# A change to a kernel

A Trainium2 kernel in raw Bass. Each change is traced through the code before it is run; then its result is given, and at the end why.

## The inputs

The reference program's inputs, by name, type and shape:

~~~text
x: float32 [32, 128, 32, 32]
L0_conv_gamma: float32 [128]
L0_conv_beta: float32 [128]
L0_conv_w_in: float32 [256, 128]
L0_conv_b_in: float32 [256]
L0_conv_w_ih: float32 [512, 256]
L0_conv_b_ih: float32 [512]
L0_conv_w_hh: float32 [512, 512]
L0_conv_b_hh: float32 [512]
L0_conv_w_out: float32 [128, 512]
L0_conv_b_out: float32 [128]
L1_attn_Wq: float32 [128, 128]
L1_attn_bq: float32 [128]
L1_attn_Wk: float32 [128, 128]
L1_attn_bk: float32 [128]
L1_attn_Wv: float32 [128, 128]
L1_attn_bv: float32 [128]
L1_attn_Wo: float32 [128, 128]
L1_attn_bo: float32 [128]
L1_attn_Ws: float32 [128, 1]
L1_attn_bs: float32 [1]
L1_ffn_gate_w: float32 [64, 128]
L1_ffn_gate_b: float32 [64]
L1_ffn_weight1: float32 [64, 129, 512]
L1_ffn_weight2: float32 [64, 513, 128]
~~~

## The kernel

This version passes the check below. Parts that the changes do not touch are left out, as marked.

~~~python
from contextlib import ExitStack
import concourse.bass as bass
from concourse import mybir
from concourse.alu_op_type import AluOpType as ALU
F32 = mybir.dt.float32
F16 = mybir.dt.float16
I32 = mybir.dt.int32
ACT = mybir.ActivationFunctionType
AX_X = mybir.AxisListType.X
B, C, L = 32, 128, 1024
GROUPS = 32
RIN, RH = 256, 512
KI, KH = RIN // 128, RH // 128
T = 8
NBLK = L // T
E, H, TOPK = 64, 512, 8
KE = H // 128
Q = 128
NQ = L // Q
WINDOW, STRIDE, FIRST = 128, 64, 4
NG = FIRST + L // STRIDE - 1
W_TOP = 2.0 ** 14
H_SCALE = 2.0 ** 12
NEG = -1.0e30
DECAY = 0.9048374180359595
SCALE = 1.0 / C ** 0.5
ACT_ID = ACT.Identity
class Chain:
    def __init__(self, eng, sem, base=0):
        self.eng, self.sem, self.base, self.n = eng, sem, base, 0
    def step(self, ins):
        self.n += 1
        ins.then_inc(self.sem, 1)
        self.eng.wait_ge(self.sem, self.base + self.n)
class Store:
    def __init__(self, nc, ctx):
        self.nc, self.ctx = nc, ctx
    def sb(self, name, shape, dt=F32):
        t = self.ctx.enter_context(self.nc.sbuf_tensor(name, shape, dt))
        return t
    def ps(self, name, shape, dt=F32):
        return self.ctx.enter_context(self.nc.psum_tensor(name, shape, dt))
    def sem(self, name):
        return self.ctx.enter_context(self.nc.semaphore(name))
def load_and_norm(nc, d, x_sb, scale_cb, shift_cb):
    NLOAD = 8
    PER = B // NLOAD
    with ExitStack() as ctx:
        st = Store(nc, ctx)
# ... lines 50 to 74 left out
        with nc.Block() as block:
            @block.sync
            def _(sp):
                sp.dma_start(group_mean[:], d["c_group_mean"]).then_inc(params_loaded, 16)
                sp.dma_start(gamma[:], d["L0_conv_gamma"]).then_inc(params_loaded, 16)
                sp.dma_start(beta[:], d["L0_conv_beta"]).then_inc(params_loaded, 16)
                for i in range(NLOAD):
                    sp.dma_start(x_sb[:, i * PER:(i + 1) * PER, :],
                                 xd[i * PER:(i + 1) * PER].rearrange("b c l -> c b l")).then_inc(x_loaded[i], 16)
            @block.tensor
            def _(pe):
                pe.wait_ge(params_loaded, 48)
                pe.wait_ge(moments_ready, 2)
                nc.tensor.matmul(ps_gn[:].rearrange("p a b -> p (a b)"), group_mean[:],
                                 moments[:].rearrange("p a b -> p (a b)")).then_inc(group_ready, 1)
            @block.gpsimd
            def _(pool):
                nc.gpsimd.memset(half_neg[:], -0.5).then_inc(pow_ready, 1)
                pool.wait_ge(pow_ready, 1)
                pool.wait_ge(var_ready, 1)
                nc.gpsimd.tensor_tensor(gr[:], t2[:], half_neg[:], ALU.pow).then_inc(rstd_ready, 1)
                pool.wait_ge(var_ready, 2)
                nc.gpsimd.tensor_tensor(bn[:, 3:4], bn[:, 2:3], half_neg[:, 0:1], ALU.pow).then_inc(rstd_ready, 1)
            @block.vector
            def _(dve):
# ... lines 100 to 131 left out
                ch.step(v.tensor_reduce(bn[:, 4:5], e2[:], AX_X, ALU.add))
                v.tensor_scalar(bn[:, 2:3], bn[:, 4:5], 1.0 / B, 1e-5, ALU.mult, ALU.add).then_inc(var_ready, 1)
                dve.wait_ge(rstd_ready, 2)
                dve.wait_ge(params_loaded, 48)
# ... lines 136 to 140 left out
def rnn_layer(nc, d, x_sb, scale_cb, shift_cb, ln_r, ln_mr, spikes):
    with ExitStack() as ctx:
        st = Store(nc, ctx)
        w_in = st.sb("w_in", [C, RIN])
        w_ih = st.sb("w_ih", [128, KI, RH])
        xg_all = st.sb("xg_all", [128, 2, T, KH, B])
        w_hh = xg_all[:].rearrange("p a t k b -> p (a t k b)").rearrange("p (k m) -> p k m", k=KH)
        w_out = st.sb("w_out", [128, KH, C])
        b_in = st.sb("b_in", [128, KI])
        b_ih = st.sb("b_ih", [128, KH])
        b_hh = st.sb("b_hh", [128, KH])
        b_g = st.sb("b_g", [128, KH])
        b_out = st.sb("b_out", [C, 1])
        stat_w = st.sb("stat_w", [C, 2, 32])
        ws = st.sb("ws", [C, 1])
        bs = st.sb("bs", [B, 1])
        mean_w = st.sb("mean_w", [C, C])
        w_abs = st.sb("w_abs", [128, 4])
        w_scale = st.sb("w_scale", [128, 2])
        w_hi = st.sb("w_hi", [128, KH, RH], F16)
        w_lo = st.sb("w_lo", [128, KH, RH], F16)
        h_hi = [st.sb(f"h_hi{p}", [128, KH, T, B], F16) for p in range(2)]
        h_lo = [st.sb(f"h_lo{p}", [128, KH, T, B], F16) for p in range(2)]
        h = [st.sb(f"h{p}", [128, KH, T, B]) for p in range(2)]
        xg = [xg_all[:, p] for p in range(2)]
        pre = [[st.sb(f"pre{s}{i}", [128, 2, B]) for i in range(2)] for s in "ab"]
        xn = st.sb("xn", [C, T, B])
        xn_s = st.sb("xn_s", [C, T, B])
        tz = st.sb("tz", [128, KI, T * B])
        inp = st.sb("inp", [128, KI, T * B])
        y = [st.sb(f"y{p}", [C, T, B]) for p in range(2)]
        ysq = st.sb("ysq", [C, T, B])
        rows = st.sb("rows", [96, B, T])
        sm = st.sb("sm", [B, 3, T])
# ... lines 175 to 180 left out
        ps_h = [[st.ps(f"ps_h{s}{i}", [128, 512]) for i in range(2)] for s in "ab"]
        ps_xg = [st.ps(f"ps_xg{i}", [128, 2, T * B]) for i in range(2)]
        ps_z = st.ps("ps_z", [128, KI, T * B])
        ps_y = st.ps("ps_y", [128, 512])
        loaded = st.sem("rnn_loaded")
        setup = st.sem("rnn_setup")
        mean_ready = st.sem("mean_ready")
        psum_ready = [st.sem(f"psum_ready_{s}") for s in "ab"]
        pre_ready = [st.sem(f"pre_ready_{s}") for s in "ab"]
        h_ready = [st.sem(f"h_ready_{s}") for s in "ab"]
        hi_ready = [st.sem(f"hi_ready_{s}") for s in "ab"]
        lo_ready = [st.sem(f"lo_ready_{s}") for s in "ab"]
        w_step = st.sem("w_step")
        w_max = st.sem("w_max")
# ... lines 195 to 199 left out
        tz_ready = st.sem("tz_ready")
        inp_ready = st.sem("inp_ready")
        xgp_ready = st.sem("xgp_ready")
        xg_ready = st.sem("xg_ready")
        yp_ready = st.sem("yp_ready")
        y_ready = st.sem("y_ready")
        ysq_ready = st.sem("ysq_ready")
        y_stored = st.sem("y_stored")
        stp_ready = st.sem("stp_ready")
# ... lines 209 to 212 left out
        lif_step = st.sem("lif_step")
        spk_ready = st.sem("spk_ready")
        NLOADS = 11
        SETUP = 8
        def tokens(g):
            return x_sb[:, :, bass.ds(g * T, T)].rearrange("c b l -> c l b")
        with nc.Block() as block:
            @block.sync
            def _(sp):
                for dst, name in ((w_in, "L0_conv_w_in"), (w_ih, "L0_conv_w_ih"),
                                  (w_out, "L0_conv_w_out"), (b_in, "L0_conv_b_in"), (b_ih, "L0_conv_b_ih"),
                                  (b_hh, "L0_conv_b_hh"), (b_out, "L0_conv_b_out"), (ws, "L1_attn_Ws"),
                                  (mean_w, "c_mean")):
                    sp.dma_start(dst[:], d[name]).then_inc(loaded, 16)
                sp.dma_start(w_hh, d["L0_conv_w_hh"]).then_inc(loaded, 16)
                sp.dma_start(bs[:], d["L1_attn_bs"].partition_broadcast(B)).then_inc(loaded, 16)
                def move(g):
                    sp.wait_ge(rows_ready, g + 1)
                    if not isinstance(g, int) or g > 0:
# ... lines 232 to 236 left out
                with sp.Fori(1, NBLK) as g:
                    move(g)
                sp.wait_ge(rows_moved, 48 * NBLK)
            def pe_inproj(pe, g):
                pe.wait_ge(xn_ready, g + 1)
                if not isinstance(g, int) or g > 0:
                    pe.wait_ge(inp_ready, g)
                for m in range(KI):
                    last = nc.tensor.matmul(ps_z[:, m, :], w_in[:, m * 128:(m + 1) * 128],
                                            xn[:].rearrange("c t b -> c (t b)"), start=(m == 0), stop=True,
                                            skip_group_check=True)
                last.then_inc(z_ready, 1)
            def pe_xgate(pe, g, m):
                if m == 0:
                    pe.wait_ge(inp_ready, g + 1)
                if m % 2 == 0 and (not isinstance(g, int) or g > 0):
                    pe.wait_ge(xg_ready, 2 * g - 1 + m // 2)
# ... lines 254 to 257 left out
                if m % 2 == 1:
                    last.then_inc(xgp_ready, 1)
            def pe_yproj(pe, g, p, half):
                if half == 0 and (not isinstance(g, int) or g > 0):
                    pe.wait_ge(rows_ready, g)
                pe.wait_ge(h_ready[half], (g + 1) * T)
                for k in (0, 1) if half == 0 else (2, 3):
                    last = nc.tensor.matmul(ps_y[:, 0:T * B], w_out[:, k, :],
                                            h[p][:, k].rearrange("q t b -> q (t b)"), start=(k == 0),
                                            stop=(k == KH - 1), skip_group_check=True)
                if half == 1:
                    last.then_inc(yp_ready, 1)
            def pe_stats(pe, g, p):
                pe.wait_ge(y_ready, g + 1)
                for i in range(2):
                    nc.tensor.matmul(ps_y[32 * i:32 * i + 32, 0:T * B], stat_w[:, i, :],
                                     y[p][:].rearrange("c t b -> c (t b)"), start=True, stop=True)
                pe.wait_ge(ysq_ready, g + 1)
                nc.tensor.matmul(ps_y[64:96, 0:T * B], stat_w[:, 0, :], ysq[:].rearrange("c t b -> c (t b)"),
                                 start=True, stop=True).then_inc(stp_ready, 1)
            def pe_block(pe, g, p, ahead1=True, ahead2=True, behind=True):
                for s in range(T):
                    i = s % 2
                    q, r = (p, s - 1) if s else (1 - p, T - 1)
                    def mm(half, ks, w, hx, first=False, last=False):
                        for k in ks:
                            for m in (2 * half, 2 * half + 1):
                                ins = nc.tensor.matmul(ps_h[half][i][:, (m % 2) * B:(m % 2 + 1) * B],
                                                       w[:, k, m * 128:(m + 1) * 128], hx[q][:, k, r, :],
                                                       start=(first and k == 0 and m % 2 == 0), stop=last,
                                                       skip_group_check=True)
                        if last:
                            ins.then_inc(psum_ready[half], 1)
                    pe.wait_ge(hi_ready[0], g * T + s + 1)
                    for half in range(2):
                        mm(half, (0, 1), w_hi, h_hi, first=True)
                        mm(half, (0, 1), w_lo, h_hi)
                    pe.wait_ge(lo_ready[0], g * T + s + 1)
                    for half in range(2):
                        mm(half, (0, 1), w_hi, h_lo)
                    pe.wait_ge(hi_ready[1], g * T + s + 1)
                    mm(0, (2, 3), w_hi, h_hi)
                    mm(0, (2, 3), w_lo, h_hi)
                    pe.wait_ge(lo_ready[1], g * T + s + 1)
                    mm(0, (2, 3), w_hi, h_lo, last=True)
                    mm(1, (2, 3), w_hi, h_hi)
                    mm(1, (2, 3), w_lo, h_hi)
                    mm(1, (2, 3), w_hi, h_lo, last=True)
                    if s < 4 and ahead1:
                        pe_xgate(pe, g + 1, s)
                    if s in (4, 5) and behind:
                        pe_yproj(pe, g - 1, 1 - p, s - 4)
                    if s == 6 and ahead2:
                        pe_inproj(pe, g + 2)
                    if s == 7 and behind:
                        pe_stats(pe, g - 1, 1 - p)
            def act_z(act, g):
                act.wait_ge(z_ready, g + 1)
                if not isinstance(g, int) or g > 0:
                    act.wait_ge(inp_ready, g)
                for m in range(KI):
                    last = nc.scalar.activation(tz[:, m, :], ps_z[:, m, :], ACT.Tanh, bias=b_in[:, m:m + 1])
                last.then_inc(tz_ready, 1)
            def act_xg(act, g, p, half):
                act.wait_ge(xgp_ready, 2 * g + half + 1)
                for m in (2 * half, 2 * half + 1):
                    last = nc.scalar.activation(xg[p][:, :, m, :],
                                                ps_xg[half][:, m % 2, :].rearrange("q (t b) -> q t b", b=B),
                                                ACT_ID, bias=b_g[:, m:m + 1])
                last.then_inc(xg_ready, 1)
            def act_rows(act, g):
                act.wait_ge(stp_ready, g + 1)
                if not isinstance(g, int) or g > 0:
                    act.wait_ge(rows_moved, 48 * g)
                nc.scalar.copy(rows[:].rearrange("q b t -> q t b"),
                               ps_y[0:96, 0:T * B].rearrange("q (t b) -> q t b", b=B)).then_inc(rows_ready, 1)
            def act_block(act, g, p, ahead1=True, ahead2=True, behind2=True):
                for s in range(T):
                    for half in range(2):
                        act.wait_ge(pre_ready[half], g * T + s + 1)
                        nc.scalar.activation(h[p][:, 2 * half:2 * half + 2, s, :], pre[half][s % 2][:], ACT.Tanh
                                             ).then_inc(h_ready[half], 1)
                    if s == 0 and behind2:
                        act_rows(act, g - 2)
                    if s in (1, 3) and ahead1:
                        act_xg(act, g + 1, 1 - p, s // 2)
                    if s == 6 and ahead2:
                        act_z(act, g + 2)
            def dve_inp(dve, g):
                dve.wait_ge(tz_ready, g + 1)
                if not isinstance(g, int) or g > 0:
                    dve.wait_ge(xgp_ready, 2 * g)
                for m in range(KI):
                    last = nc.vector.scalar_tensor_tensor(inp[:, m, :], ps_z[:, m, :], b_in[:, m:m + 1],
                                                          tz[:, m, :], ALU.add, ALU.subtract)
                last.then_inc(inp_ready, 1)
            def dve_y(dve, g, p, free=True):
                dve.wait_ge(yp_ready, g + 1)
                if free:
                    dve.wait_ge(y_stored, g - 1)
                nc.vector.scalar_tensor_tensor(y[p][:], ps_y[:, 0:T * B].rearrange("c (t b) -> c t b", b=B),
                                               b_out[:, 0:1], tokens(g), ALU.add, ALU.add).then_inc(y_ready, 1)
            def dve_var(dve, g):
                dve.wait_ge(rows_moved, 48 * g + 48)
                ch = Chain(dve, var_step, g * 2)
                ch.step(nc.vector.tensor_tensor(ln_t[:, 0, :], sm[:, 0, :], sm[:, 0, :], ALU.mult))
                ch.step(nc.vector.tensor_tensor(ln_t[:, 1, :], sm[:, 2, :], ln_t[:, 0, :], ALU.subtract))
                nc.vector.tensor_scalar(ln_t[:, 2, :], ln_t[:, 1, :], 0.0, 1e-5, ALU.max, ALU.add
                                        ).then_inc(sm_ready, 1)
            def dve_lif(dve, g, p, s):
                if s == 0:
                    dve.wait_ge(cur_ready, g + 1)
# ... lines 370 to 375 left out
                    nc.vector.tensor_scalar(spikes[:, bass.ds(g * T, T)], memp[:], 1.0, None, ALU.is_ge
                                            ).then_inc(spk_ready, 1)
                    dve.wait_ge(spk_ready, g + 1)
            def dve_block(dve, g, p, ahead2=True, behind=True, behind2=True, behind3=True):
                dve.wait_ge(xg_ready, 2 * g + 2)
                for s in range(T):
                    for half in range(2):
                        dve.wait_ge(psum_ready[half], g * T + s + 1)
                        nc.vector.scalar_tensor_tensor(
                            pre[half][s % 2][:].rearrange("q m b -> q (m b)"), ps_h[half][s % 2][:, 0:2 * B],
                            w_scale[:, 1:2], xg[p][:, s, 2 * half:2 * half + 2, :].rearrange("q m b -> q (m b)"),
                            ALU.mult, ALU.add).then_inc(pre_ready[half], 1)
                    for half in range(2):
                        ks = slice(2 * half, 2 * half + 2)
                        dve.wait_ge(h_ready[half], g * T + s + 1)
                        nc.vector.tensor_scalar(h_hi[p][:, ks, s, :], h[p][:, ks, s, :], H_SCALE, None, ALU.mult
                                                ).then_inc(hi_ready[half], 1)
                        dve.wait_ge(hi_ready[half], g * T + s + 2)
                        nc.vector.scalar_tensor_tensor(h_lo[p][:, ks, s, :], h[p][:, ks, s, :], H_SCALE,
                                                       h_hi[p][:, ks, s, :], ALU.mult, ALU.subtract
                                                       ).then_inc(lo_ready[half], 1)
                    if s == 4 and behind2:
                        dve_var(dve, g - 2)
                    if s == 5 and behind:
                        dve_y(dve, g - 1, 1 - p, behind3)
                    if behind3:
                        dve_lif(dve, g - 3, 1 - p, s)
                    if s == 7 and ahead2:
                        dve_inp(dve, g + 2)
            def pool_xn(pool, g):
                if not isinstance(g, int) or g > 0:
                    pool.wait_ge(z_ready, g)
                nc.gpsimd.tensor_tensor(xn_s[:], tokens(g), scale_cb[:].unsqueeze(1).to_broadcast([C, T, B]),
                                        ALU.mult).then_inc(xn_step, 1)
                pool.wait_ge(xn_step, g + 1)
                nc.gpsimd.tensor_tensor(xn[:], xn_s[:], shift_cb[:].unsqueeze(1).to_broadcast([C, T, B]),
                                        ALU.add).then_inc(xn_ready, 1)
            def pool_y(pool, g, p):
                pool.wait_ge(y_ready, g + 1)
                if not isinstance(g, int) or g > 0:
                    pool.wait_ge(stp_ready, g)
                nc.gpsimd.tensor_tensor(ysq[:], y[p][:], y[p][:], ALU.mult).then_inc(ysq_ready, 1)
                nc.gpsimd.tensor_copy(tokens(g), y[p][:]).then_inc(y_stored, 1)
            def pool_ln(pool, g, p, free=True):
                pool.wait_ge(sm_ready, g + 1)
                mean, dot = sm[:, 0, :], sm[:, 1, :]
# ... lines 422 to 428 left out
                    pool.wait_ge(spk_ready, g - 1)
                nc.gpsimd.tensor_tensor(cur[p][:], ln_t[:, 4, :], bs[:, 0:1].to_broadcast([B, T]), ALU.add
                                        ).then_inc(cur_ready, 1)
            def pool_block(pool, g, p, ahead2=True, behind=True, behind2=True, behind3=True):
                if behind2:
                    pool_ln(pool, g - 2, p, behind3)
                if ahead2:
                    pool_xn(pool, g + 2)
                if behind:
                    pool_y(pool, g - 1, 1 - p)
            FRONT, TAIL = 4, 2
            def run(eng, one):
                for g in range(FRONT):
                    one(eng, g, g % 2)
                with eng.Fori(0, (NBLK - FRONT - TAIL) // 2) as it:
                    for q in range(2):
                        one(eng, it * 2 + (FRONT + q), q)
                for g in range(NBLK - TAIL, NBLK):
                    one(eng, g, g % 2)
            def near(g, lo=0, hi=NBLK):
                return not isinstance(g, int) or lo <= g < hi
            @block.tensor
            def _(pe):
                pe.wait_ge(loaded, 16 * NLOADS)
                nc.tensor.matmul(ps_y[:, 0:1], mean_w[:], ws[:]).then_inc(mean_ready, 1)
                pe.wait_ge(setup, SETUP)
                pe_inproj(pe, 0)
                for m in range(KH):
                    pe_xgate(pe, 0, m)
                pe_inproj(pe, 1)
                run(pe, lambda e, g, p: pe_block(e, g, p, near(g + 1), near(g + 2), near(g - 1)))
                pe_yproj(pe, NBLK - 1, 1, 0)
                pe_yproj(pe, NBLK - 1, 1, 1)
                pe_stats(pe, NBLK - 1, 1)
            @block.scalar
            def _(act):
                act.wait_ge(loaded, 16 * NLOADS)
                act.wait_ge(setup, SETUP)
                act_z(act, 0)
                act_xg(act, 0, 0, 0)
                act_xg(act, 0, 0, 1)
                act_z(act, 1)
                run(act, lambda e, g, p: act_block(e, g, p, near(g + 1), near(g + 2), near(g - 2)))
                act_rows(act, NBLK - 2)
                act_rows(act, NBLK - 1)
            @block.vector
            def _(dve):
                v = nc.vector
                dve.wait_ge(loaded, 16 * NLOADS)
                v.tensor_reduce(w_abs[:, 0:1], w_hh.rearrange("p k m -> p (k m)"), AX_X, ALU.max,
                                apply_absolute_value=True).then_inc(w_max, 1)
                v.memset(mem[:], 0.0).then_inc(setup, 1)
                v.memset(half_neg[:], -0.5).then_inc(setup, 1)
                v.memset(one8[:], 1.0).then_inc(setup, 1)
                v.tensor_tensor(b_g[:], b_ih[:], b_hh[:], ALU.add).then_inc(setup, 1)
                for half in range(2):
                    ks = slice(2 * half, 2 * half + 2)
                    v.memset(h_hi[1][:, ks, T - 1, :], 0.0).then_inc(hi_ready[half], 1)
                    v.memset(h_lo[1][:, ks, T - 1, :], 0.0).then_inc(lo_ready[half], 1)
                dve.wait_ge(w_max, 2)
                ch = Chain(dve, w_step)
                ch.step(v.tensor_scalar(w_abs[:, 2:3], w_abs[:, 1:2], 1e-30, None, ALU.max))
                ch.step(v.tensor_scalar(w_abs[:, 3:4].bitcast(I32), w_abs[:, 2:3].bitcast(I32), 0x7F800000, None,
                                        ALU.bitwise_and))
                ch.step(v.reciprocal(w_abs[:, 2:3], w_abs[:, 3:4]))
                ch.step(v.tensor_scalar(w_scale[:, 0:1], w_abs[:, 2:3], W_TOP, None, ALU.mult))
                v.tensor_scalar(w_scale[:, 1:2], w_abs[:, 3:4], 1.0 / (W_TOP * H_SCALE), None, ALU.mult
                                ).then_inc(setup, 1)
                ch.step(v.tensor_scalar(w_hi[:], w_hh, w_scale[:, 0:1], None, ALU.mult))
                v.scalar_tensor_tensor(w_lo[:], w_hh, w_scale[:, 0:1], w_hi[:], ALU.mult, ALU.subtract
                                       ).then_inc(setup, 1)
                dve.wait_ge(mean_ready, 1)
                ch.step(v.tensor_tensor(w_abs[:, 2:3], ws[:], ps_y[:, 0:1], ALU.subtract))
                v.memset(stat_w[:, 0, :], 1.0 / C).then_inc(setup, 1)
                v.tensor_copy(stat_w[:, 1, :], w_abs[:, 2:3].to_broadcast([C, 32])).then_inc(setup, 1)
                dve.wait_ge(setup, SETUP)
                dve_inp(dve, 0)
                dve_inp(dve, 1)
                run(dve, lambda e, g, p: dve_block(e, g, p, near(g + 2), near(g - 1), near(g - 2), near(g - 3)))
                dve_y(dve, NBLK - 1, 1)
                dve_var(dve, NBLK - 2)
                for s in range(T):
                    dve_lif(dve, NBLK - 3, 1, s)
                dve_var(dve, NBLK - 1)
                for g in (NBLK - 2, NBLK - 1):
                    for s in range(T):
                        dve_lif(dve, g, g % 2, s)
            @block.gpsimd
            def _(pool):
                pool.wait_ge(w_max, 1)
                nc.gpsimd.partition_all_reduce(w_abs[:, 1:2], w_abs[:, 0:1], 128, bass.bass_isa.ReduceOp.max
                                               ).then_inc(w_max, 1)
                pool.wait_ge(setup, SETUP)
                pool.wait_ge(loaded, 16 * NLOADS)
                pool_xn(pool, 0)
                pool_xn(pool, 1)
                run(pool, lambda e, g, p: pool_block(e, g, p, near(g + 2), near(g - 1), near(g - 2), near(g - 3)))
                pool_ln(pool, NBLK - 2, 0)
                pool_y(pool, NBLK - 1, 1)
                pool_ln(pool, NBLK - 1, 1)
def after(g, n=1):
    return not isinstance(g, int) or g >= n
def apart(eng, sem):
    eng.sem_inc(sem, 1)
# ... lines 533 to 542 left out
        st = Store(nc, ctx)
# ... lines 544 to 553 left out
        loaded = st.sem("mask_loaded")
        ready = st.sem("mask_inputs_ready")
        counted = st.sem("counted")
        step = st.sem("mask_step")
# ... lines 558 to 560 left out
            def _(sp):
                for dst, name in ((tri, "c_tri"), (wv_t, "L1_attn_Wv"), (wo, "L1_attn_Wo"), (bv, "L1_attn_bv")):
                    sp.dma_start(dst[:], d[name]).then_inc(loaded, 16)
                sp.dma_start(d["s_ln"][0], ln_r[:]).then_inc(saved, 16)
                sp.dma_start(d["s_ln"][1], ln_mr[:]).then_inc(saved, 16)
                sp.wait_ge(saved, 32)
            @block.tensor
            def _(pe):
                pe.wait_ge(ready, 1)
                for h in range(2):
                    last = nc.tensor.matmul(ps_n[:, h, :], ones[:], spikes[:, h * 512:(h + 1) * 512])
                last.then_inc(counted, 1)
                pe.wait_ge(loaded, 64)
                nc.tensor.matmul(ps_w[:, 0, 0:C], wv_t[:], wo[:])
                pe.wait_ge(ready, 2)
                nc.tensor.matmul(ps_w[:, 1, 0:C], bv_cols[:], wo[:]).then_inc(counted, 1)
# ... lines 577 to 599 left out
def attention(nc, d, x_sb, mask, wvo, bvo):
    NK = 2 * Q + NG
    LAG_T, LAG_V = 2, 3
    with ExitStack() as ctx:
        st = Store(nc, ctx)
# ... lines 605 to 622 left out
        loaded = st.sem("attn_loaded")
# ... lines 624 to 877 left out
def route(nc, d, x_sb, pooled):
    NP = B // 2
    GONE = -3.0e38
    with ExitStack() as ctx:
        st = Store(nc, ctx)
# ... lines 883 to 905 left out
        loaded = st.sem("route_loaded")
# ... lines 907 to 1136 left out
def experts(nc, d, pooled):
    G = 4
    NGRP = E // G
    with ExitStack() as ctx:
        st = Store(nc, ctx)
# ... lines 1142 to 1154 left out
        loaded = st.sem("experts_loaded")
# ... lines 1156 to 1220 left out
            def _(pool):
                def one(g, half, p):
                    if after(g, 2):
                        pool.wait_ge(h_done, g - 1)
                    apart(pool, waits_apart)
                    nc.gpsimd.tensor_copy(xe[p][:], pooled[:, bass.ds(g * G, G), :]).then_inc(xe_ready, 1)
                pipelined(pool, NGRP, 2, 0, one)
# ... lines 1228 to 1255 left out
def combine(nc, d, x_sb, out):
    NP = B // 2
    with ExitStack() as ctx:
        st = Store(nc, ctx)
# ... lines 1260 to 1268 left out
            def _(act):
                def one(j, half, jp):
                    if after(j, 2):
                        act.wait_ge(mm_done, 4 * j - 4)
                    act.dma_start(wn[jp][:], d["s_wn"][bass.ds(j, 1)].rearrange("j e l -> (j e) l")
                                  ).then_inc(in_loaded[jp], 16)
                    act.dma_start(oe[jp][:], d["s_oe"][bass.ds(j * 2, 2)].rearrange("b e o -> (b e) o")
                                  ).then_inc(in_loaded[jp], 16)
                pipelined(act, NP, 2, 0, one)
# ... lines 1278 to 1290 left out
            def _(dve):
                def one(j, half, jp):
                    for q in range(2):
                        for h in range(2):
                            k = 2 * q + h
                            dve.wait_ge(mm_done, 4 * j + k + 1)
                            xs = x_sb[:, bass.ds(j * 2 + q, 1), h * 512:(h + 1) * 512].rearrange("c b l -> c (b l)")
                            nc.vector.tensor_tensor(xs, ps[4 * jp + k][:], xs, ALU.add).then_inc(added, 1)
                pipelined(dve, NP, 2, 0, one)
            @block.sync
            def _(sp):
                with sp.Fori(0, B) as b:
                    sp.wait_ge(added, b * 2 + 2)
                    sp.dma_start(out[bass.ds(b, 1)].rearrange("b c l -> c (b l)"),
                                 x_sb[:, bass.ds(b, 1), :].rearrange("c b l -> c (b l)")).then_inc(stored, 16)
                sp.wait_ge(stored, 16 * B)
def build(nc, d, out):
    with ExitStack() as ctx:
        st = Store(nc, ctx)
# ... lines 1310 to 1330 left out
def kernel(**inputs):
# ... lines 1332 to 1337 left out
    ch = np.arange(C)
# ... lines 1339 to 1373 left out
    for name, v in a.items():
        arrays["in_" + name] = np.ascontiguousarray(v)
        d[name] = nc.dram_tensor("in_" + name, v.shape, F32, kind="ExternalInput").ap()
    out = nc.dram_tensor("out_y", (B, C, L), F32, kind="ExternalOutput").ap()
    d["s_ln"] = nc.dram_tensor("s_ln", (2, B, L), F32, kind="Internal").ap()
    d["s_wn"] = nc.dram_tensor("s_wn", (B // 2, 2 * E, L), F32, kind="Internal").ap()
    d["s_oe"] = nc.dram_tensor("s_oe", (B, E, C), F32, kind="Internal").ap()
# ... lines 1381 to 1384 left out
~~~

## The check

Each version is built for the chip and then run in the instruction-level simulator with its race detector on. The run must end, and the outputs must be finite and agree with the reference within bounds. A version can fail by a data race, a semaphore race, a deadlock, NaN or inf, wrong values, a read of memory that it has not written, or a refusal by the build. The simulator fills memory that was never written with NaN and refuses most reads of bytes that still belong to an earlier tile. The race detector takes semaphore waits and drains, with what follows from them, as order. Queue order serves between TensorE's matmuls and transposes, except in the row-tile case below; on another engine it does not order a compute instruction's write after an earlier compute instruction's read, whatever the distance. It also counts as data races, when nothing orders them, two engines on one PSUM bank and 32-partition quadrant, reads included; two matmuls from different row tiles of one tiling mode into one bank and quadrant; and two Pool instructions in which different Q7 cores both read or both write the same 16 partitions, the cores being counted from each operand's start partition. A wait on an engine's compute instruction covers its earlier compute instructions. Most reads of SBUF or PSUM bytes last written under another tensor's name are refused, padding included.

## Change 1, to the kernel above

~~~diff
--- before.py
+++ after.py
@@ -20,7 +20,7 @@
 WINDOW, STRIDE, FIRST = 128, 64, 4
 NG = FIRST + L // STRIDE - 1
 W_TOP = 2.0 ** 14
-H_SCALE = 2.0 ** 12
+LO_SCALE = 2.0 ** 12
 NEG = -1.0e30
 DECAY = 0.9048374180359595
 SCALE = 1.0 / C ** 0.5
@@ -145,7 +145,6 @@
         w_ih = st.sb("w_ih", [128, KI, RH])
         xg_all = st.sb("xg_all", [128, 2, T, KH, B])
         w_hh = xg_all[:].rearrange("p a t k b -> p (a t k b)").rearrange("p (k m) -> p k m", k=KH)
-        w_out = st.sb("w_out", [128, KH, C])
         b_in = st.sb("b_in", [128, KI])
         b_ih = st.sb("b_ih", [128, KH])
         b_hh = st.sb("b_hh", [128, KH])
@@ -155,20 +154,28 @@
         ws = st.sb("ws", [C, 1])
         bs = st.sb("bs", [B, 1])
         mean_w = st.sb("mean_w", [C, C])
-        w_abs = st.sb("w_abs", [128, 4])
-        w_scale = st.sb("w_scale", [128, 2])
+        w_abs = st.sb("w_abs", [128, 4, 2])
+        w_scale = st.sb("w_scale", [128, 2, 2])
         w_hi = st.sb("w_hi", [128, KH, RH], F16)
         w_lo = st.sb("w_lo", [128, KH, RH], F16)
+        w_hi_s = st.sb("w_hi_s", [128, KH, RH], F16)
+        o_hi = st.sb("o_hi", [128, KH, C], F16)
+        o_lo = st.sb("o_lo", [128, KH, C], F16)
+        o_hi_s = st.sb("o_hi_s", [128, KH, C], F16)
+        ws_c = st.sb("ws_c", [C, 1])
         h_hi = [st.sb(f"h_hi{p}", [128, KH, T, B], F16) for p in range(2)]
         h_lo = [st.sb(f"h_lo{p}", [128, KH, T, B], F16) for p in range(2)]
-        h = [st.sb(f"h{p}", [128, KH, T, B]) for p in range(2)]
+        h = [st.sb(f"h_{s}", [128, 2, B]) for s in "ab"]
+        hi4 = [st.sb(f"hi4_{s}", [128, 2, B], F16) for s in "ab"]
         xg = [xg_all[:, p] for p in range(2)]
         pre = [[st.sb(f"pre{s}{i}", [128, 2, B]) for i in range(2)] for s in "ab"]
         xn = st.sb("xn", [C, T, B])
         xn_s = st.sb("xn_s", [C, T, B])
         tz = st.sb("tz", [128, KI, T * B])
+        w_out = tz[:].rearrange("p k n -> p (k n)").rearrange("p (k m) -> p k m", k=KH)
         inp = st.sb("inp", [128, KI, T * B])
-        y = [st.sb(f"y{p}", [C, T, B]) for p in range(2)]
+        yb = st.sb("yb", [C, T, B])
+        y = st.sb("y", [C, T, B])
         ysq = st.sb("ysq", [C, T, B])
         rows = st.sb("rows", [96, B, T])
         sm = st.sb("sm", [B, 3, T])
@@ -187,8 +194,9 @@
         mean_ready = st.sem("mean_ready")
         psum_ready = [st.sem(f"psum_ready_{s}") for s in "ab"]
         pre_ready = [st.sem(f"pre_ready_{s}") for s in "ab"]
+        hi_ready = [st.sem(f"hi_ready_{s}") for s in "ab"]
         h_ready = [st.sem(f"h_ready_{s}") for s in "ab"]
-        hi_ready = [st.sem(f"hi_ready_{s}") for s in "ab"]
+        hi4_ready = [st.sem(f"hi4_ready_{s}") for s in "ab"]
         lo_ready = [st.sem(f"lo_ready_{s}") for s in "ab"]
         w_step = st.sem("w_step")
         w_max = st.sem("w_max")
@@ -202,6 +210,7 @@
         xgp_ready = st.sem("xgp_ready")
         xg_ready = st.sem("xg_ready")
         yp_ready = st.sem("yp_ready")
+        yb_ready = st.sem("yb_ready")
         y_ready = st.sem("y_ready")
         ysq_ready = st.sem("ysq_ready")
         y_stored = st.sem("y_stored")
@@ -213,18 +222,19 @@
         lif_step = st.sem("lif_step")
         spk_ready = st.sem("spk_ready")
         NLOADS = 11
-        SETUP = 8
+        SETUP = 11
         def tokens(g):
             return x_sb[:, :, bass.ds(g * T, T)].rearrange("c b l -> c l b")
         with nc.Block() as block:
             @block.sync
             def _(sp):
                 for dst, name in ((w_in, "L0_conv_w_in"), (w_ih, "L0_conv_w_ih"),
-                                  (w_out, "L0_conv_w_out"), (b_in, "L0_conv_b_in"), (b_ih, "L0_conv_b_ih"),
+                                  (b_in, "L0_conv_b_in"), (b_ih, "L0_conv_b_ih"),
                                   (b_hh, "L0_conv_b_hh"), (b_out, "L0_conv_b_out"), (ws, "L1_attn_Ws"),
                                   (mean_w, "c_mean")):
                     sp.dma_start(dst[:], d[name]).then_inc(loaded, 16)
                 sp.dma_start(w_hh, d["L0_conv_w_hh"]).then_inc(loaded, 16)
+                sp.dma_start(w_out, d["L0_conv_w_out"]).then_inc(loaded, 16)
                 sp.dma_start(bs[:], d["L1_attn_bs"].partition_broadcast(B)).then_inc(loaded, 16)
                 def move(g):
                     sp.wait_ge(rows_ready, g + 1)
@@ -258,20 +268,21 @@
                 if m % 2 == 1:
                     last.then_inc(xgp_ready, 1)
             def pe_yproj(pe, g, p, half):
-                if half == 0 and (not isinstance(g, int) or g > 0):
+                if half == 0 and after(g):
                     pe.wait_ge(rows_ready, g)
-                pe.wait_ge(h_ready[half], (g + 1) * T)
-                for k in (0, 1) if half == 0 else (2, 3):
-                    last = nc.tensor.matmul(ps_y[:, 0:T * B], w_out[:, k, :],
-                                            h[p][:, k].rearrange("q t b -> q (t b)"), start=(k == 0),
-                                            stop=(k == KH - 1), skip_group_check=True)
+                for k in (2 * half, 2 * half + 1):
+                    for n, (w, hx) in enumerate(((o_hi, h_hi), (o_lo, h_hi), (o_hi_s, h_lo))):
+                        last = nc.tensor.matmul(ps_y[:, 0:T * B], w[:, k, :],
+                                                hx[p][:, k].rearrange("q t b -> q (t b)"),
+                                                start=(k == 0 and n == 0), stop=(k == KH - 1 and n == 2),
+                                                skip_group_check=True)
                 if half == 1:
                     last.then_inc(yp_ready, 1)
-            def pe_stats(pe, g, p):
+            def pe_stats(pe, g):
                 pe.wait_ge(y_ready, g + 1)
                 for i in range(2):
                     nc.tensor.matmul(ps_y[32 * i:32 * i + 32, 0:T * B], stat_w[:, i, :],
-                                     y[p][:].rearrange("c t b -> c (t b)"), start=True, stop=True)
+                                     y[:].rearrange("c t b -> c (t b)"), start=True, stop=True)
                 pe.wait_ge(ysq_ready, g + 1)
                 nc.tensor.matmul(ps_y[64:96, 0:T * B], stat_w[:, 0, :], ysq[:].rearrange("c t b -> c (t b)"),
                                  start=True, stop=True).then_inc(stp_ready, 1)
@@ -288,29 +299,30 @@
                                                        skip_group_check=True)
                         if last:
                             ins.then_inc(psum_ready[half], 1)
+                    lo_chunks, hi_chunks = (0, 1), (2, 3)
                     pe.wait_ge(hi_ready[0], g * T + s + 1)
                     for half in range(2):
-                        mm(half, (0, 1), w_hi, h_hi, first=True)
-                        mm(half, (0, 1), w_lo, h_hi)
+                        mm(half, lo_chunks, w_hi, h_hi, first=True)
+                        mm(half, lo_chunks, w_lo, h_hi)
+                    pe.wait_ge(hi_ready[1], g * T + s + 1)
+                    mm(0, hi_chunks, w_hi, h_hi)
+                    mm(0, hi_chunks, w_lo, h_hi)
                     pe.wait_ge(lo_ready[0], g * T + s + 1)
-                    for half in range(2):
-                        mm(half, (0, 1), w_hi, h_lo)
-                    pe.wait_ge(hi_ready[1], g * T + s + 1)
-                    mm(0, (2, 3), w_hi, h_hi)
-                    mm(0, (2, 3), w_lo, h_hi)
+                    mm(0, lo_chunks, w_hi_s, h_lo)
+                    mm(1, lo_chunks, w_hi_s, h_lo)
                     pe.wait_ge(lo_ready[1], g * T + s + 1)
-                    mm(0, (2, 3), w_hi, h_lo, last=True)
-                    mm(1, (2, 3), w_hi, h_hi)
-                    mm(1, (2, 3), w_lo, h_hi)
-                    mm(1, (2, 3), w_hi, h_lo, last=True)
-                    if s < 4 and ahead1:
-                        pe_xgate(pe, g + 1, s)
-                    if s in (4, 5) and behind:
-                        pe_yproj(pe, g - 1, 1 - p, s - 4)
-                    if s == 6 and ahead2:
+                    mm(0, hi_chunks, w_hi_s, h_lo, last=True)
+                    mm(1, hi_chunks, w_hi, h_hi)
+                    mm(1, hi_chunks, w_lo, h_hi)
+                    mm(1, hi_chunks, w_hi_s, h_lo, last=True)
+                    if s in (0, 1) and behind:
+                        pe_yproj(pe, g - 1, 1 - p, s)
+                    if s in (2, 3, 5, 6) and ahead1:
+                        pe_xgate(pe, g + 1, (2, 3, 5, 6).index(s))
+                    if s == 4 and behind:
+                        pe_stats(pe, g - 1)
+                    if s == 7 and ahead2:
                         pe_inproj(pe, g + 2)
-                    if s == 7 and behind:
-                        pe_stats(pe, g - 1, 1 - p)
             def act_z(act, g):
                 act.wait_ge(z_ready, g + 1)
                 if not isinstance(g, int) or g > 0:
@@ -331,32 +343,38 @@
                     act.wait_ge(rows_moved, 48 * g)
                 nc.scalar.copy(rows[:].rearrange("q b t -> q t b"),
                                ps_y[0:96, 0:T * B].rearrange("q (t b) -> q t b", b=B)).then_inc(rows_ready, 1)
-            def act_block(act, g, p, ahead1=True, ahead2=True, behind2=True):
+            def act_y(act, g):
+                act.wait_ge(yp_ready, g + 1)
+                if after(g):
+                    act.wait_ge(y_ready, g)
+                nc.scalar.activation(yb[:], ps_y[:, 0:T * B].rearrange("c (t b) -> c t b", b=B), ACT_ID,
+                                     bias=b_out[:, 0:1], scale=w_scale[:, 1, 1:2]).then_inc(yb_ready, 1)
+            def act_block(act, g, p, ahead1=True, ahead2=True, behind=True):
                 for s in range(T):
                     for half in range(2):
                         act.wait_ge(pre_ready[half], g * T + s + 1)
-                        nc.scalar.activation(h[p][:, 2 * half:2 * half + 2, s, :], pre[half][s % 2][:], ACT.Tanh
-                                             ).then_inc(h_ready[half], 1)
-                    if s == 0 and behind2:
-                        act_rows(act, g - 2)
-                    if s in (1, 3) and ahead1:
-                        act_xg(act, g + 1, 1 - p, s // 2)
-                    if s == 6 and ahead2:
+                        nc.scalar.activation(h_hi[p][:, 2 * half:2 * half + 2, s, :], pre[half][s % 2][:],
+                                             ACT.Tanh).then_inc(hi_ready[half], 1)
+                        nc.scalar.activation(h[half][:], pre[half][s % 2][:], ACT.Tanh).then_inc(h_ready[half], 1)
+                    if s == 1 and behind:
+                        act_y(act, g - 1)
+                    if s == 3 and ahead1:
+                        act_xg(act, g + 1, 1 - p, 0)
+                    if s == 4 and behind:
+                        act_rows(act, g - 1)
+                    if s == 6 and ahead1:
+                        act_xg(act, g + 1, 1 - p, 1)
+                    if s == 7 and ahead2:
                         act_z(act, g + 2)
-            def dve_inp(dve, g):
-                dve.wait_ge(tz_ready, g + 1)
-                if not isinstance(g, int) or g > 0:
-                    dve.wait_ge(xgp_ready, 2 * g)
-                for m in range(KI):
-                    last = nc.vector.scalar_tensor_tensor(inp[:, m, :], ps_z[:, m, :], b_in[:, m:m + 1],
-                                                          tz[:, m, :], ALU.add, ALU.subtract)
-                last.then_inc(inp_ready, 1)
-            def dve_y(dve, g, p, free=True):
-                dve.wait_ge(yp_ready, g + 1)
-                if free:
-                    dve.wait_ge(y_stored, g - 1)
-                nc.vector.scalar_tensor_tensor(y[p][:], ps_y[:, 0:T * B].rearrange("c (t b) -> c t b", b=B),
-                                               b_out[:, 0:1], tokens(g), ALU.add, ALU.add).then_inc(y_ready, 1)
+            def dve_inp(dve, g, m):
+                if m == 0:
+                    dve.wait_ge(tz_ready, g + 1)
+                    if after(g):
+                        dve.wait_ge(xgp_ready, 2 * g)
+                ins = nc.vector.scalar_tensor_tensor(inp[:, m, :], ps_z[:, m, :], b_in[:, m:m + 1], tz[:, m, :],
+                                                     ALU.add, ALU.subtract)
+                if m == KI - 1:
+                    ins.then_inc(inp_ready, 1)
             def dve_var(dve, g):
                 dve.wait_ge(rows_moved, 48 * g + 48)
                 ch = Chain(dve, var_step, g * 2)
@@ -376,32 +394,30 @@
                     nc.vector.tensor_scalar(spikes[:, bass.ds(g * T, T)], memp[:], 1.0, None, ALU.is_ge
                                             ).then_inc(spk_ready, 1)
                     dve.wait_ge(spk_ready, g + 1)
-            def dve_block(dve, g, p, ahead2=True, behind=True, behind2=True, behind3=True):
+            def dve_block(dve, g, p, ahead1=True, behind=True, behind2=True):
                 dve.wait_ge(xg_ready, 2 * g + 2)
                 for s in range(T):
                     for half in range(2):
                         dve.wait_ge(psum_ready[half], g * T + s + 1)
                         nc.vector.scalar_tensor_tensor(
                             pre[half][s % 2][:].rearrange("q m b -> q (m b)"), ps_h[half][s % 2][:, 0:2 * B],
-                            w_scale[:, 1:2], xg[p][:, s, 2 * half:2 * half + 2, :].rearrange("q m b -> q (m b)"),
+                            w_scale[:, 1, 0:1], xg[p][:, s, 2 * half:2 * half + 2, :].rearrange("q m b -> q (m b)"),
                             ALU.mult, ALU.add).then_inc(pre_ready[half], 1)
                     for half in range(2):
                         ks = slice(2 * half, 2 * half + 2)
+                        dve.wait_ge(hi_ready[half], g * T + s + 2)
+                        nc.vector.tensor_scalar(hi4[half][:], h_hi[p][:, ks, s, :], LO_SCALE, None, ALU.mult
+                                                ).then_inc(hi4_ready[half], 1)
                         dve.wait_ge(h_ready[half], g * T + s + 1)
-                        nc.vector.tensor_scalar(h_hi[p][:, ks, s, :], h[p][:, ks, s, :], H_SCALE, None, ALU.mult
-                                                ).then_inc(hi_ready[half], 1)
-                        dve.wait_ge(hi_ready[half], g * T + s + 2)
-                        nc.vector.scalar_tensor_tensor(h_lo[p][:, ks, s, :], h[p][:, ks, s, :], H_SCALE,
-                                                       h_hi[p][:, ks, s, :], ALU.mult, ALU.subtract
-                                                       ).then_inc(lo_ready[half], 1)
-                    if s == 4 and behind2:
-                        dve_var(dve, g - 2)
-                    if s == 5 and behind:
-                        dve_y(dve, g - 1, 1 - p, behind3)
-                    if behind3:
-                        dve_lif(dve, g - 3, 1 - p, s)
-                    if s == 7 and ahead2:
-                        dve_inp(dve, g + 2)
+                        dve.wait_ge(hi4_ready[half], g * T + s + 1)
+                        nc.vector.scalar_tensor_tensor(h_lo[p][:, ks, s, :], h[half][:], LO_SCALE, hi4[half][:],
+                                                       ALU.mult, ALU.subtract).then_inc(lo_ready[half], 1)
+                    if s in (0, 1) and ahead1:
+                        dve_inp(dve, g + 1, s)
+                    if behind2:
+                        dve_lif(dve, g - 2, p, s)
+                    if s == 7 and behind:
+                        dve_var(dve, g - 1)
             def pool_xn(pool, g):
                 if not isinstance(g, int) or g > 0:
                     pool.wait_ge(z_ready, g)
@@ -410,12 +426,14 @@
                 pool.wait_ge(xn_step, g + 1)
                 nc.gpsimd.tensor_tensor(xn[:], xn_s[:], shift_cb[:].unsqueeze(1).to_broadcast([C, T, B]),
                                         ALU.add).then_inc(xn_ready, 1)
-            def pool_y(pool, g, p):
+            def pool_y(pool, g):
+                pool.wait_ge(yb_ready, g + 1)
+                if after(g):
+                    pool.wait_ge(stp_ready, g)
+                nc.gpsimd.tensor_tensor(y[:], yb[:], tokens(g), ALU.add).then_inc(y_ready, 1)
                 pool.wait_ge(y_ready, g + 1)
-                if not isinstance(g, int) or g > 0:
-                    pool.wait_ge(stp_ready, g)
-                nc.gpsimd.tensor_tensor(ysq[:], y[p][:], y[p][:], ALU.mult).then_inc(ysq_ready, 1)
-                nc.gpsimd.tensor_copy(tokens(g), y[p][:]).then_inc(y_stored, 1)
+                nc.gpsimd.tensor_tensor(ysq[:], y[:], y[:], ALU.mult).then_inc(ysq_ready, 1)
+                nc.gpsimd.tensor_copy(tokens(g), y[:]).then_inc(y_stored, 1)
             def pool_ln(pool, g, p, free=True):
                 pool.wait_ge(sm_ready, g + 1)
                 mean, dot = sm[:, 0, :], sm[:, 1, :]
@@ -429,13 +447,12 @@
                     pool.wait_ge(spk_ready, g - 1)
                 nc.gpsimd.tensor_tensor(cur[p][:], ln_t[:, 4, :], bs[:, 0:1].to_broadcast([B, T]), ALU.add
                                         ).then_inc(cur_ready, 1)
-            def pool_block(pool, g, p, ahead2=True, behind=True, behind2=True, behind3=True):
-                if behind2:
-                    pool_ln(pool, g - 2, p, behind3)
+            def pool_block(pool, g, p, ahead2=True, behind=True, behind2=True):
                 if ahead2:
                     pool_xn(pool, g + 2)
                 if behind:
-                    pool_y(pool, g - 1, 1 - p)
+                    pool_y(pool, g - 1)
+                    pool_ln(pool, g - 1, 1 - p, behind2)
             FRONT, TAIL = 4, 2
             def run(eng, one):
                 for g in range(FRONT):
@@ -457,9 +474,11 @@
                     pe_xgate(pe, 0, m)
                 pe_inproj(pe, 1)
                 run(pe, lambda e, g, p: pe_block(e, g, p, near(g + 1), near(g + 2), near(g - 1)))
+                for half in range(2):
+                    pe.wait_ge(lo_ready[half], L + 1)
                 pe_yproj(pe, NBLK - 1, 1, 0)
                 pe_yproj(pe, NBLK - 1, 1, 1)
-                pe_stats(pe, NBLK - 1, 1)
+                pe_stats(pe, NBLK - 1)
             @block.scalar
             def _(act):
                 act.wait_ge(loaded, 16 * NLOADS)
@@ -468,14 +487,16 @@
                 act_xg(act, 0, 0, 0)
                 act_xg(act, 0, 0, 1)
                 act_z(act, 1)
-                run(act, lambda e, g, p: act_block(e, g, p, near(g + 1), near(g + 2), near(g - 2)))
-                act_rows(act, NBLK - 2)
+                run(act, lambda e, g, p: act_block(e, g, p, near(g + 1), near(g + 2), near(g - 1)))
+                act_y(act, NBLK - 1)
                 act_rows(act, NBLK - 1)
             @block.vector
             def _(dve):
                 v = nc.vector
                 dve.wait_ge(loaded, 16 * NLOADS)
-                v.tensor_reduce(w_abs[:, 0:1], w_hh.rearrange("p k m -> p (k m)"), AX_X, ALU.max,
+                v.tensor_reduce(w_abs[:, 0, 0:1], w_hh.rearrange("p k m -> p (k m)"), AX_X, ALU.max,
+                                apply_absolute_value=True)
+                v.tensor_reduce(w_abs[:, 0, 1:2], w_out.rearrange("p k m -> p (k m)"), AX_X, ALU.max,
                                 apply_absolute_value=True).then_inc(w_max, 1)
                 v.memset(mem[:], 0.0).then_inc(setup, 1)
                 v.memset(half_neg[:], -0.5).then_inc(setup, 1)
@@ -487,44 +508,41 @@
                     v.memset(h_lo[1][:, ks, T - 1, :], 0.0).then_inc(lo_ready[half], 1)
                 dve.wait_ge(w_max, 2)
                 ch = Chain(dve, w_step)
-                ch.step(v.tensor_scalar(w_abs[:, 2:3], w_abs[:, 1:2], 1e-30, None, ALU.max))
-                ch.step(v.tensor_scalar(w_abs[:, 3:4].bitcast(I32), w_abs[:, 2:3].bitcast(I32), 0x7F800000, None,
+                ch.step(v.tensor_scalar(w_abs[:, 3, :], w_abs[:, 1, :], 1e-30, None, ALU.max))
+                ch.step(v.tensor_scalar(w_abs[:, 2, :].bitcast(I32), w_abs[:, 3, :].bitcast(I32), 0x7F800000, None,
                                         ALU.bitwise_and))
-                ch.step(v.reciprocal(w_abs[:, 2:3], w_abs[:, 3:4]))
-                ch.step(v.tensor_scalar(w_scale[:, 0:1], w_abs[:, 2:3], W_TOP, None, ALU.mult))
-                v.tensor_scalar(w_scale[:, 1:2], w_abs[:, 3:4], 1.0 / (W_TOP * H_SCALE), None, ALU.mult
-                                ).then_inc(setup, 1)
-                ch.step(v.tensor_scalar(w_hi[:], w_hh, w_scale[:, 0:1], None, ALU.mult))
-                v.scalar_tensor_tensor(w_lo[:], w_hh, w_scale[:, 0:1], w_hi[:], ALU.mult, ALU.subtract
-                                       ).then_inc(setup, 1)
+                ch.step(v.reciprocal(w_abs[:, 3, :], w_abs[:, 2, :]))
+                ch.step(v.tensor_scalar(w_scale[:, 0, :], w_abs[:, 3, :], W_TOP, None, ALU.mult))
+                v.tensor_scalar(w_scale[:, 1, :], w_abs[:, 2, :], 1.0 / W_TOP, None, ALU.mult).then_inc(setup, 1)
+                for i, (w, hi, lo, hi_s) in enumerate(((w_hh, w_hi, w_lo, w_hi_s), (w_out, o_hi, o_lo, o_hi_s))):
+                    scale = w_scale[:, 0, i:i + 1]
+                    ch.step(v.tensor_scalar(hi[:], w, scale, None, ALU.mult))
+                    v.scalar_tensor_tensor(lo[:], w, scale, hi[:], ALU.mult, ALU.subtract).then_inc(setup, 1)
+                    v.tensor_scalar(hi_s[:], hi[:], 1.0 / LO_SCALE, None, ALU.mult).then_inc(setup, 1)
                 dve.wait_ge(mean_ready, 1)
-                ch.step(v.tensor_tensor(w_abs[:, 2:3], ws[:], ps_y[:, 0:1], ALU.subtract))
+                ch.step(v.tensor_tensor(ws_c[:], ws[:], ps_y[:, 0:1], ALU.subtract))
                 v.memset(stat_w[:, 0, :], 1.0 / C).then_inc(setup, 1)
-                v.tensor_copy(stat_w[:, 1, :], w_abs[:, 2:3].to_broadcast([C, 32])).then_inc(setup, 1)
+                v.tensor_copy(stat_w[:, 1, :], ws_c[:].to_broadcast([C, 32])).then_inc(setup, 1)
                 dve.wait_ge(setup, SETUP)
-                dve_inp(dve, 0)
-                dve_inp(dve, 1)
-                run(dve, lambda e, g, p: dve_block(e, g, p, near(g + 2), near(g - 1), near(g - 2), near(g - 3)))
-                dve_y(dve, NBLK - 1, 1)
-                dve_var(dve, NBLK - 2)
+                dve_inp(dve, 0, 0)
+                dve_inp(dve, 0, 1)
+                run(dve, lambda e, g, p: dve_block(e, g, p, near(g + 1), near(g - 1), near(g - 2)))
                 for s in range(T):
-                    dve_lif(dve, NBLK - 3, 1, s)
+                    dve_lif(dve, NBLK - 2, 0, s)
                 dve_var(dve, NBLK - 1)
-                for g in (NBLK - 2, NBLK - 1):
-                    for s in range(T):
-                        dve_lif(dve, g, g % 2, s)
+                for s in range(T):
+                    dve_lif(dve, NBLK - 1, 1, s)
             @block.gpsimd
             def _(pool):
                 pool.wait_ge(w_max, 1)
-                nc.gpsimd.partition_all_reduce(w_abs[:, 1:2], w_abs[:, 0:1], 128, bass.bass_isa.ReduceOp.max
+                nc.gpsimd.partition_all_reduce(w_abs[:, 1, :], w_abs[:, 0, :], 128, bass.bass_isa.ReduceOp.max
                                                ).then_inc(w_max, 1)
                 pool.wait_ge(setup, SETUP)
                 pool.wait_ge(loaded, 16 * NLOADS)
                 pool_xn(pool, 0)
                 pool_xn(pool, 1)
-                run(pool, lambda e, g, p: pool_block(e, g, p, near(g + 2), near(g - 1), near(g - 2), near(g - 3)))
-                pool_ln(pool, NBLK - 2, 0)
-                pool_y(pool, NBLK - 1, 1)
+                run(pool, lambda e, g, p: pool_block(e, g, p, near(g + 2), near(g - 1), near(g - 2)))
+                pool_y(pool, NBLK - 1)
                 pool_ln(pool, NBLK - 1, 1)
 def after(g, n=1):
     return not isinstance(g, int) or g >= n
~~~

### Trace

1. Hunks in order.
 - `H_SCALE` becomes `LO_SCALE`, same value.
 - Buffers: `w_out` becomes a view of `tz`. `w_abs` and `w_scale` gain a column. New are `w_hi_s`, `o_hi`, `o_lo`, `o_hi_s`, `ws_c`, `hi4` and `yb`. `h` shrinks to one step per half, and `y` becomes a single buffer.
 - Semaphores: `hi4_ready` and `yb_ready` are added, and `SETUP` goes from 8 to 11.
 - DMA: the `w_out` load moves out of the list.
 - PE: `pe_yproj` uses fp16 triples, the matmuls in `pe_block` are reordered, and the side jobs move (yproj s=0,1; xgate 2,3,5,6; stats 4; inproj 7).
 - ACT: two tanh per half; `act_y` is new; rows move to g-1.
 - DVE: `dve_y` is removed, `dve_inp` is split and moved to g+1, lif moves to g-2, var to g-1 at s=7.
 - Pool: xn, y, ln order; y is added on Pool.
 - Setup and tails are rewritten.

2. Counts. Loads: 8 in the list, then `w_hh`, `w_out`, `bs`, so 11 = `NLOADS`. Setup: `mem`, `half_neg`, `one8`, `b_g` (4), `w_scale[:, 1, :]` (5), lo and hi_s for two weights (9), two for `stat_w` (11). Both agree. SBUF: removed 2048 for `w_out` and 8192 for `h`; added 4096 + 3072 + 512 + 256 and a few small columns; y plus yb equals the old pair. The total shrinks. PSUM stays at 8 banks.

3. Does `w_out` on `tz` get overwritten early? 4x128 equals 2x256 floats and the name is the same. Its readers are DVE setup instructions ahead of the last setup increments; `act_z` writes `tz` after `act.wait_ge(setup, SETUP)`. Ordered.

4. Setup chain. The first `tensor_reduce` has no increment, but the second one's `w_max` covers it. Pool reduces `[128, 2]`. The rows of `w_abs` go 3<-1, 2<-3, 3<-2 with a `ch.step` each, so the rewrite of row 3 follows its reader. `lo` and `hi_s` read `hi` after its step. `ws_c` is written, stepped, then copied. Every new name is written whole before use.

5. Arithmetic. `h_lo` = 4096(h - hi) and `w_hi_s` = w_hi/4096, so the product is w_hi(h - hi), and the unscaling is 2^e/W_TOP. `hi4` is at most 4096, which fits fp16 and is an exact power-of-two scaling. w_hi stays below 2^15. The recurrent column is `w_scale[:, 1, 0:1]` and the output column `[:, 1, 1:2]`, matching the enumerate order. The omitted lo*lo term is as small as before. The Trainium skill's ScalarE page allows scale and bias as per-partition pointers, so `act_y` is legal.

6. `hi_ready` is now raised by DVE (memset, value 1) and by ACT. Can a wait be met by either? ACT's first increment follows `setup`, which DVE raises after the memsets, so the order is fixed. PE waits g*T+s+1: 1 at the start (memset), 2 at s=1 (ACT's s=0). DVE waits g*T+s+2. At the end 1025 = L+1. Consistent.

7. Single `h[half]` and `hi4[half]`. ACT rewrites `h[half]` at s+1 after `pre_ready`, which DVE issues after the `h_lo` of step s; covered. DVE rewrites `hi4` at s+1: queue order does not serve, but DVE first waits both `psum_ready` for s+1, and PE raised them after waiting `lo_ready[0]` and `[1]` of step s. Closed. `pre[half][i]` is read by two tanh; DVE waits `h_ready`, on the second, before s+2 rewrites it.

8. `h_hi[p]` and `h_lo[p]` are rewritten in block g; their last readers, yproj(g-2), ran on PE in block g-1, ahead of the `psum_ready` of block g. yproj(g-1) half 0 at s=0 follows `lo_ready[0] >= gT+1`, half 1 at s=1 likewise; the tail has explicit waits. PSUM starts: in `pe_yproj`, k=0, n=0 only for `ps_y`; for `ps_h` the first k=0 even m, which is still issued first.

9. `ps_y` bank. yproj(g-1) waits `rows_ready >= g-1`, so ACT's earlier read is finished. `act_y(g-1)` waits `yp_ready >= g`. Stats wait `y_ready >= g`, raised by Pool after `yb_ready`, so ACT's read is over. `act_rows` waits `stp_ready`. No two engines meet. `yb` is rewritten after `y_ready >= g`, Pool's read.

10. Removed waits: `dve_y` held the only wait on `y_stored`. Who now orders `tensor_copy(tokens(g), y[:])` before the next write of `y`? `stp_ready` covers only up to `ysq`. In block g+2 pool_xn's `pool.wait_ge(xn_step, ...)` waits on a later Pool instruction and so covers the copy. Blocks 126 and 127 have no xn. There, for copy(125): DVE block 127 s=0 lif(125) waits `cur_ready >= 126`, raised after the copy; then `pre` of s=1, ACT's tanh, act_y(126), `yb_ready`, Pool's write of y(126). The same chain one block earlier covers copy(124). For copy(126) against y(127) that chain is absent: DVE waits `cur_ready >= 127` only after the run. What lies between is `pool_ln(126)`, whose middle is left out. Its last printed op reads `ln_t[:, 4, :]`; the DVE lines shown write only rows 0 to 2, so if Pool writes row 4 that read needs a Pool completion wait, which would cover the copy too. That is a dependency inference, with the line itself unseen.

11. `tz`, `inp`, `ps_z`. dve_inp(g+1, 0) at s=0 waits `tz_ready >= g+2`, from act_z(g+1) in block g-1 s=7, and `xgp_ready >= 2g+2`, from xgate(g) in block g-1 s=6. `inp_ready` on m=1 covers m=0. xgate(g+1, 0) at s=2 needs `inp_ready >= g+2`, available from DVE s=1. inproj(g+2) at s=7 needs the same, plus `xn_ready >= g+3`, from Pool at the head of block g. No circle.

12. act_xg at s=3 needs xgate m=1 at PE s=3, at s=6 m=3 at PE s=6; each follows that step's psum. It writes `xg[1-p]`, whose readers (DVE block g-1) precede the awaited `pre_ready`.

13. Circle through the norm? Block g: act_y(g-1) s=1, Pool y(g-1), stats s=4, act_rows(g-1) s=4, move(g-1), dve_var(g-1) s=7, pool_ln(g-1), then lif(g-1) in block g+1 s=0. Pool y(g-1) must first pass ln(g-2), which needs `sm_ready` from DVE block g-1. Always backward. Some waits in `move` are left out; printed counts keep their relation. Parity: lif(g-2, p) and pool_ln(g-1, 1-p) match `cur`. `ln_t` rows 0 to 2 are rewritten after lif(g-2) waited `cur_ready >= g-1`.

14. Tail: act_y(127), stats(127), act_rows(127); lif(126), var(127), lif(127); Pool y(127), ln(127). Each wait, 127 or 128, is reached.

15. Weighing. No printed line yields a fault. The riskiest access is Pool's write of the single `y` after the copy. `xn_step` closes it in the middle, the `cur_ready` path near the end, and for the last block the ordering that `pool_ln` must hold internally. The forecast is a pass, with that last point and the unseen lines as the residual risk.

Verdict before the run: it passes the check (chance of passing: 82 in 100).

### Result

The version passed the check.

## Why change 1 passed

A near version deadlocked:

~~~text
DeadlockException: Deadlock detected!
simulate(): machine quiescent with 5 timeline(s) still parked — deadlock:
  The program has branches, so an instruction said to be still to come may never run.
  Core 0: DVE is stuck at I-4761 (EventSemaphore, just before kernel.py:374): rnn_setup (Sem117) is 11 and must be >= 12. Everything found on this core that adds to it has run; DVE I-4759 (TensorCopy, kernel.py:525) is the last in program order.
  Core 0: PE is stuck at I-483 (EventSemaphore, just before kernel.py:255): rnn_setup (Sem117) is 11 and must be >= 12. Everything found on this core that adds to it has run; DVE I-4759 (TensorCopy, kernel.py:525) is the last in program order.
[cut]
~~~

From that version to this one:

~~~diff
--- before.py
+++ after.py
@@ -223,5 +223,5 @@
         spk_ready = st.sem("spk_ready")
         NLOADS = 11
-        SETUP = 12
+        SETUP = 11
         def tokens(g):
             return x_sb[:, :, bass.ds(g * T, T)].rearrange("c b l -> c l b")
~~~

The count behind `SETUP` is the easiest thing here to get wrong, because the change adds setup work and a constant must follow it. By the code's rule, `wait_ge(setup, SETUP)` returns only if the increments reach `SETUP`.

- `mem`, `half_neg`, `one8`, `b_g`: 4
- `w_scale[:, 1, :]`: 5
- the loop over two weights, one increment for `lo` and one for `hi_s` each: 9
- the memset and the copy into `stat_w`: 11

The kernel before the change had 4 + 1 + 1 + 2 = 8, matching `SETUP = 8`.

The near version differs only in `SETUP = 12`. Its message says `rnn_setup` "is 11 and must be >= 12" for DVE and PE, that everything adding to it has run, and that the TensorCopy I-4759 is the last in program order, which fits the copy into `stat_w`. ACT and Pool issue the same wait, so they are likely among the five parked timelines; the message is cut there. On a chip the same unmet wait would hang (not run).

The other delicate place is the single `y`, with no wait left on `y_stored`. The `xn_step` wait and the path through `cur_ready` order the copy before the next write. For `y` of block 127 the order must come from left-out lines of `pool_ln`.

The trace in hindsight. The forecast was right. Step 2 decided it: its 11 setup increments are the number the near version's message reports.

One step is false. Step 14 says "Each wait, 127 or 128, is reached." The printed tail also waits for `lo_ready` at L + 1 = 1025, for `rows_moved` at 48 x 127 = 6096 in `act_rows` and at 48 x 128 = 6144 in `dve_var`. All are reachable, so the conclusion stands.

Step 10 rested on left-out lines of `pool_ln` for the copy of block 126 against `y` of block 127, and said so; step 13 likewise on `move`. The pass settles both for the checker, without showing the lines.

To carry over. When a change adds or removes instructions that raise a setup semaphore, recount every increment, loop trips included, against the constant its waits use. When it also merges two buffers into one, find which remaining wait orders the last read before the next write, in the final blocks too.
